# A change to a kernel

A Trainium2 kernel in raw Bass. Each change is traced through the code before it is run; then its result is given, and at the end why.

## The inputs

From the reference program:

~~~python
kernel_name = 'mk_gnn_ffn_d1_gnn_r16_01e7d6'
~~~

The reference program's inputs, by name, type and shape:

~~~text
x: float32 [625, 512]
src: int32 [10625]
dst: int32 [10625]
L0_gnn_eps: float32 []
L0_gnn_W1: float32 [512, 1024]
L0_gnn_b1: float32 [1024]
L0_gnn_g1: float32 [1024]
L0_gnn_be1: float32 [1024]
L0_gnn_W2: float32 [1024, 512]
L0_gnn_b2: float32 [512]
L0_gnn_g2: float32 [512]
L0_gnn_be2: float32 [512]
L0_ffn_Wr: float32 [512, 64]
L0_ffn_sWg: float32 [2, 512, 512]
L0_ffn_sWu: float32 [2, 512, 512]
L0_ffn_sWd: float32 [2, 512, 512]
L0_ffn_Wg: float32 [64, 512, 512]
L0_ffn_Wu: float32 [64, 512, 512]
L0_ffn_Wd: float32 [64, 512, 512]
~~~

## The kernel

This version passes the check below. Parts that the changes do not touch are left out, as marked.

~~~python
import concourse.bass as bass
from concourse import mybir
from contextlib import ExitStack
f32 = mybir.dt.float32
f32r = mybir.dt.float32r
bf16 = mybir.dt.bfloat16
i16 = mybir.dt.int16
i32 = mybir.dt.int32
u32 = mybir.dt.uint32
ALU = mybir.AluOpType
ACT = mybir.ActivationFunctionType
AX = mybir.AxisListType
def gnn_moe_kernel(nc, x_in, src_in, dst_in, eps_in, W1, b1, g1, be1, W2, b2, g2, be2,
                   Wr, sWg, sWu, sWd, Wg, Wu, Wd, out):
    N, D = x_in.shape
    NE = src_in.shape[0]
    H = W1.shape[1]
    E = Wg.shape[0]
# ... lines 19 to 21 left out
    P = 125
    T = N // P
    C = NE // P
    assert N == T * P and NE == C * P and D == 512 and H == 2 * D and E == 64
    KD = D // 128
    KH = H // 128
# ... lines 28 to 37 left out
    NP = 2 * HALF
# ... lines 39 to 43 left out
    MAXOV = 64
# ... lines 45 to 63 left out
    with ctx:
# ... lines 65 to 95 left out
        ident = m("ident", [128, 128], f32)
# ... lines 97 to 99 left out
        before = m("before", [P, P], bf16)
# ... lines 101 to 103 left out
        pidx = m("pidx", [128, 1], f32)
# ... lines 105 to 118 left out
        negm = m("negm", [P, T], f32)
        st6 = m("st6", [128, T, 6], f32)
        mv = m("mv", [128, T, 2], f32)
        veps = m("veps", [128, T], f32)
        vroot = m("vroot", [128, T], f32)
        rstd = m("rstd", [128, T], f32)
# ... lines 125 to 136 left out
        wr_f = m("wr_f", [128, KD, E], f32)
        cntL = m("cntL", [E, 128], f32)
        numL = m("numL", [E, 128], f32)
        iotaAB = m("iotaAB", [128, 2, 128], f32)
        x_sb = rX.place("x_sb", [P, T, D], f32)
        h0 = rH0.place("h0", [P, T, D], f32)
        rH0.rewind()
        xn = rH0.place("xn", [P, T, D], f32)
# ... lines 145 to 153 left out
        z2 = rAT.place("z2", [128, KD, NP], f32)
        lg = rAT.place("lg", [P, T, E + 2], f32)
# ... lines 156 to 158 left out
        kcol = rAT.place("kcol", [E, 4], f32)
        st4 = rAT.place("st4", [P, T, KD, 6], f32)
# ... lines 161 to 169 left out
        hT = rHT.place("hT", [128, KD, NP], f32)
        rHT.rewind()
        xnT = rHT.place("xnT", [128, KD, N], f32)
# ... lines 173 to 202 left out
        sw = [rOh.place(f"sw{i}", [128, KD, 512], f32) for i in range(3)]
# ... lines 204 to 213 left out
        gate = rRt.place("gate", [P, T, E], f32)
# ... lines 215 to 218 left out
        gates = rRt.place("gates", [128, E, 2], f32)
        cntb = rRt.place("cntb", [128, E], f32)
        rOh.at += 0
# ... lines 222 to 228 stand in the diff
        x_tab = nc.dram_tensor("x_tab", [N, D], f32, kind="Internal").ap()
        def sem(name):
            return ctx.enter_context(nc.semaphore(name))
        s_edges, s_x, s_vec, s_eps, s_wr = (sem(n) for n in
                                            ("edges_in", "x_in", "vectors_in", "eps_in", "router_in"))
        s_w1 = [sem(f"w1_in{i}") for i in range(2)]
        s_w2 = [sem(f"w2_in{i}") for i in range(2)]
        s_sw = [sem(f"shared_in{i}") for i in range(3)]
        s_ring = [sem(f"ring_in{i}") for i in range(NR)]
        s_pre = sem("prefilled")
        s_cst = sem("constants")
        s_v = sem("vector_step")
        s_a = sem("scalar_step")
        s_edgef, s_touch, s_rank, s_code, s_sel, s_col, s_round = (sem(n) for n in (
            "edges_float", "groups_touched", "chunk_ranks", "edge_codes", "chunk_choice", "chosen_columns", "rounds"))
        s_vecT, s_sm, s_vis, s_atc, s_h0, s_hi, s_lo, s_nrm, s_xs = (sem(n) for n in (
            "vectors_T", "group_onehots", "group_visited", "aT_copied", "h0_ready", "h0_rounded", "h0_rest", "norm_ready",
            "extra_round"))
        s_agg, s_hrow, s_hrT, s_hT = (sem(n) for n in ("aggregated", "h_rows", "h_rows_T", "hT_ready"))
        s_xagg, s_xrow, s_xT, s_hadd = (sem(n) for n in ("extra_aggregated", "extra_rows", "extra_rows_T", "hT_added"))
        s_colm, s_rep = sem("columns_ready"), sem("columns_spread")
# ... lines 250 to 256 stand in the diff
        s_oneh, s_prep, s_idx = sem("slot_onehot"), sem("slot_product"), sem("index_ready")
        s_ids, s_gts = sem("first_row_products"), sem("first_gates_ready")
        s_perm, s_moved, s_sorted = (sem(n) for n in ("order_matrix", "order_product", "sorted"))
        s_ovc, s_ovB, s_ov = sem("extra_cols"), sem("extra_spread"), sem("extra_ready")
        s_lv = sem("extra_step")
        s_acc, s_acc0 = sem("base_sum"), sem("first_sum")
        s_sg, s_su, s_sd = sem("shared_gate"), sem("shared_up"), sem("shared_down")
        s_ssilu, s_smul, s_sy = sem("shared_silu"), sem("shared_h"), sem("shared_added")
        s_g, s_u, s_th, s_d, s_tx = (sem(n) for n in ("gate_product", "up_product", "h_T", "down_product", "x_T"))
        s_silu, s_mul, s_hc, s_y = (sem(n) for n in ("silu_done", "h_done", "hT_copied", "y_ready"))
        s_xg = [sem(f"x_gathered{i}") for i in range(NX)]
        s_xc = sem("xT_copied")
        s_go = sem("indirect_let_through")
        s_scat = sem("y_added")
        s_base = sem("base_added")
# ... lines 272 to 286 left out
        def pieces(i):
            r, j = items[i]
            return PIECES if r < 2 and j >= PARTED else 1
        uses = [sum(pieces(i) for i in range(s, len(items), NR)) for s in range(NR)]
        def slot_of(r, j):
            return item_of[r, j] % NR
        def landed(r, j):
            i = item_of[r, j]
            return 16 * sum(pieces(a) for a in range(i % NR, i + 1, NR))
# ... lines 296 to 299 left out
        unit_at = {0: units[GAP]}
        late = units[GAP + 1:]
        free = [j for j in range(FIXED, FIXED + E - LAST - NBIG) if j not in (SPREAD + 4, SPREAD + 5)]
# ... lines 303 to 308 stand in the diff
            sp.dma_start(dst_i[:], dst_in.rearrange("(c p) -> c p", p=P)).then_inc(s_edges, 16)
            sp.dma_start(src_i[:], src_in.rearrange("(c p) -> c p", p=P)).then_inc(s_edges, 16)
            for a, b in PARTS:
                sp.dma_start(x_sb[a:b, :, :], x_in.rearrange("(t p) d -> p t d", p=P)[a:b, :, :]).then_inc(s_x, 16)
            for i in range(2):
                sp.dma_start(w1[i][:], w1_of[i]).then_inc(s_w1[i], 16)
            for i in range(2):
                sp.dma_start(w2[i][:], w2_of[i]).then_inc(s_w2[i], 16)
            for r in range(3):
                sp.dma_start(sw[r][:], shared[r][0]).then_inc(s_sw[r], 16)
            done = (s_g, s_u, s_d)
            number = {j: j for j in range(FIXED)}
            for i, (r, j) in enumerate(items):
                if i == 4:
                    sp.wait_ge(s_hT, T)
                if i == 8:
                    sp.wait_ge(s_z, KH)
                if i == 10:
# ... lines 327 to 336 stand in the diff
                    r0, j0 = items[i - NR]
                    sp.wait_ge(done[r0], j0 + 1)
                if j not in number:
                    if j == FIXED:
                        sp.wait_ge(s_sorted, 1)
                    number[j] = sp.value_load(order[0:1, RANK[j]:RANK[j] + 1], min_val=0, max_val=E - 1)
                if r == 2 and CAPS[j] == BIG:
                    sp.dma_start(ring[i % NR][:].rearrange("p (h b) n -> p h b n", h=2),
                                 down_pairs[number[j]]).then_inc(s_ring[i % NR], 16)
                else:
                    n = KD // pieces(i)
                    for k in range(0, KD, n):
                        sp.dma_start(ring[i % NR][:, k:k + n, :],
                                     experts[r][number[j]][:, k:k + n, :]).then_inc(s_ring[i % NR], 16)
            sp.wait_ge(s_ov, 1)
            total = sp.value_load(ovrow[0:1, 2 * MAXOV:2 * MAXOV + 1], min_val=0, max_val=MAXOV)
            with sp.If(total > 0):
                with sp.Fori(0, total) as o:
                    e = sp.value_load(ovrow[0:1, bass.ds(o + MAXOV, 1)], min_val=0, max_val=E - 1)
                    sp.wait_ge(s_d, o + E)
                    for r in range(2):
                        sp.dma_start(ring[r][:], experts[r][e]).then_inc(s_ring[r], 16)
                    sp.dma_start(ring[2][:].rearrange("p (h b) n -> p h b n", h=2), down_pairs[e]).then_inc(s_ring[2], 16)
            sp.wait_ge(s_base, 32)
            sp.wait_ge(s_scat, 16 * E)
        @block.gpsimd
        def _(pool):
            g = nc.gpsimd
            imp = dict(allow_small_or_imprecise_dtypes=True)
            g.iota(grp_lo[:], pattern=[[G, NG]], base=0, channel_multiplier=0, **imp).then_inc(s_cst, 1)
            g.iota(grp_hi[:], pattern=[[G, NG]], base=G, channel_multiplier=0, **imp).then_inc(s_cst, 1)
            g.memset(before[:], 1.0).then_inc(s_cst, 1)
            pool.wait_ge(s_cst, 3)
            g.affine_select(out=before[:], in_=before[:], compare_op=ALU.is_gt, fill=0.0, base=0,
                            pattern=[[1, P]], channel_multiplier=-1).then_inc(s_cst, 1)
            g.memset(ones_b[:], 1.0).then_inc(s_cst, 1)
            g.iota(iota_u[:], pattern=[[1, U]], base=-int(FAR), channel_multiplier=0, **imp).then_inc(s_cst, 1)
            g.iota(grp_of[:], pattern=[[G, NG], [0, U]], base=0, channel_multiplier=0, **imp).then_inc(s_cst, 1)
            g.iota(iota_s[:], pattern=[[1, P]], base=-P, channel_multiplier=0).then_inc(s_cst, 1)
            g.iota(iota_m[:], pattern=[[0, U], [1000, T], [1, G]], base=1000, channel_multiplier=0).then_inc(s_cst, 1)
            g.iota(steps[:], pattern=[[U, XROUNDS]], base=U, channel_multiplier=0, **imp).then_inc(s_cst, 1)
            g.memset(ident[:], 0.0).then_inc(s_cst, 1)
            pool.wait_ge(s_cst, 11)
            g.affine_select(out=ident[:], in_=ident[:], compare_op=ALU.not_equal, fill=1.0, base=0,
                            pattern=[[-1, 128]], channel_multiplier=1).then_inc(s_cst, 1)
            g.iota(pidx[:], pattern=[[0, 1]], base=0, channel_multiplier=1, **imp).then_inc(s_cst, 1)
            g.memset(zrows[:], 0.0).then_inc(s_cst, 1)
            pool.wait_ge(s_cst, 14)
            full = N // 128
            rest = full * 128 + EVEN
            g.dma_start(out[0:full * 128, :].rearrange("(t p) d -> p t d", p=128),
                        zrows[:].unsqueeze(1).broadcast_to([128, full, D])).then_inc(s_pre, 16)
            g.dma_start(out[full * 128:rest, :], zrows[0:EVEN, :]).then_inc(s_pre, 16)
            g.dma_start(out[rest:N, :], zrows[0:N - rest, :]).then_inc(s_pre, 16)
            g.memset(ones_f[:], 1.0).then_inc(s_cst, 1)
            g.iota(iotaAB[:, 0, :], pattern=[[0, 2], [1, BIG]], base=-int(FAR), channel_multiplier=0,
                   **imp).then_inc(s_cst, 1)
            g.iota(iotaAB[:, 1, :], pattern=[[0, 4], [1, SMALL]], base=BIG - int(FAR), channel_multiplier=0,
                   **imp).then_inc(s_cst, 1)
            g.iota(ntok[:], pattern=[[P, T]], base=-2 * int(FAR), channel_multiplier=1, **imp).then_inc(s_cst, 1)
            g.iota(gid[:, :, :, 0], pattern=[[128, T], [0, E]], base=0, channel_multiplier=0, **imp).then_inc(s_cst, 1)
            g.iota(gid[:, :, :, 1], pattern=[[P - 128, T], [0, E]], base=0, channel_multiplier=1, **imp).then_inc(s_cst, 1)
# ... lines 399 to 439 left out
            total = pool.value_load(ovrow[0:1, 2 * MAXOV:2 * MAXOV + 1], min_val=0, max_val=MAXOV)
# ... lines 441 to 453 left out
        def _(act):
            sc = nc.scalar
            at = 0
            for v, k in ((b1, KH), (g1, KH), (be1, KH), (b2, KD), (g2, KD), (be2, KD)):
# ... lines 458 to 464 stand in the diff
                              ACT.Copy).then_inc(s_atc, 1)
                sc.activation(out_t[:, 4, :, :], ps[0:P, q + 1, 0:P].rearrange("p (t d) -> p t d", t=T),
                              ACT.Copy).then_inc(s_atc, 1)
# ... lines 468 to 472 left out
            def hT_copy(b):
                act.wait_ge(s_hrT, b + 1)
                sc.activation(hT[:, :, b * P:(b + 1) * P],
                              ps[:, 6 + b % 2, 0:KD * P].rearrange("p (k n) -> p k n", k=KD), ACT.Copy).then_inc(s_hT, 1)
            def spread(b):
                for g in range(b * GB, (b + 1) * GB):
                    if g >= NREP:
                        act.wait_ge(s_sm, g - NREP + 1)
                    sc.activation(rep[g % NREP][:], col_m[:, g * U:(g + 1) * U].unsqueeze(2).broadcast_to([P, U, P]),
                                  ACT.Copy).then_inc(s_rep, 1)
# ... lines 483 to 487 left out
            sc.activation(vroot[0:P, :], veps[0:P, :], ACT.Sqrt).then_inc(s_root, 1)
            act.wait_ge(s_nrm, 1)
            for t in range(T):
                sc.activation(h0_hi[:, t, :], x_sb[:, t, :], ACT.Identity, bias=negm[:, t:t + 1],
                              scale=rstd[0:P, t:t + 1]).then_inc(s_hi, 1)
                sc.activation(h0[:, t, :], x_sb[:, t, :], ACT.Identity, bias=negm[:, t:t + 1],
                              scale=rstd[0:P, t:t + 1]).then_inc(s_h0, 1)
# ... lines 495 to 516 left out
            def z_copy(i, dst, bias):
                act.wait_ge(s_z, i + 1)
                q = 2 * (i % 2)
                sc.activation(dst.rearrange("p (h n) -> p h n", h=2), ps[:, q:q + 2, 0:HALF], ACT.Identity,
                              bias=vcols[:, bias:bias + 1]).then_inc(s_zc, 1)
            act.wait_ge(s_vecT, 2)
            act.wait_ge(s_agg, T)
            z_copy(0, zb[:, 0, :], 0)
            for f in range(KH):
                act.wait_ge(s_var, 2 + f)
                sc.activation(vroot[:, 0:1], veps[:, 0:1], ACT.Sqrt).then_inc(s_root, 1)
                if f + 1 < KH:
                    if f >= 1:
                        act.wait_ge(s_r, f)
                    z_copy(f + 1, zb[:, (f + 1) % 2, :], f + 1)
# ... lines 532 to 569 stand in the diff
                              ACT.Silu).then_inc(s_ssilu, 1)
            def unit(e, n):
                if n < NGU:
                    shared_silu(e * NGU + n)
                if e + 1 < NS:
                    if n == NGU - 1:
                        act.dma_start(sw[0][:], shared[0][e + 1]).then_inc(s_sw[0], 16)
                    if n == NGU:
                        act.wait_ge(s_su, NGU * (e + 1))
                        act.dma_start(sw[1][:], shared[1][e + 1]).then_inc(s_sw[1], 16)
                    if n == NPIECE - 1:
                        act.wait_ge(s_sd, T * (e + 1))
                        act.dma_start(sw[2][:], shared[2][e + 1]).then_inc(s_sw[2], 16)
            def x_copy(j, h, rows):
# ... lines 584 to 586 left out
                sc.activation(xT[h][:, :, 0:rows], ps[:, 4, 0:KD * rows].rearrange("p (k n) -> p k n", k=KD),
                              ACT.Copy).then_inc(s_xc, 1)
            def silu(j, h, wide):
# ... lines 590 to 595 left out
                sc.activation(o, i, ACT.Silu).then_inc(s_silu, 1)
            def h_copy(j, wide):
                act.wait_ge(s_th, j + 1)
                sc.activation(hTj[:, 0:wide], ps[:, 2, 0:wide], ACT.Copy).then_inc(s_hc, 1)
# ... lines 600 to 634 left out
        def _(dve):
            v = nc.vector
            n_v = [0]
            def link(ins):
                n_v[0] += 1
                ins.then_inc(s_v, 1)
# ... lines 641 to 648 left out
            dve.wait_ge(s_cst, 2)
            link(v.tensor_scalar(touchf[:], grp_hi[:], cmin[:], None, ALU.is_gt))
            v.scalar_tensor_tensor(touch[:], grp_lo[:], cmax[:], touchf[:], ALU.is_le, ALU.mult).then_inc(s_touch, 1)
# ... lines 652 to 654 left out
            v.scalar_tensor_tensor(src_s[:], src_t[:], -float(P), srcf[:], ALU.mult, ALU.add).then_inc(s_code, 1)
            v.scalar_tensor_tensor(code_m[:], src_t[:], 1000.0, dstf[:], ALU.mult, ALU.add).then_inc(s_code, 1)
# ... lines 657 to 660 left out
            dve.wait_ge(s_cst, 7)
# ... lines 662 to 666 left out
            def group_onehots(g, slot, spread):
# ... lines 668 to 672 left out
                else:
                    last = v.tensor_tensor(one_m[slot][:], iota_m[:], col_m[:, c].unsqueeze(2).broadcast_to([P, U, P]),
# ... lines 675 to 685 left out
            dve.wait_ge(s_cst, 9)
            def newton(n, m_):
                link(v.reciprocal(rstd[0:m_, 0:n], vroot[0:m_, 0:n]))
                link(v.tensor_tensor(vtmp[0:m_, 0:n], rstd[0:m_, 0:n], rstd[0:m_, 0:n], ALU.mult))
# ... lines 690 to 696 stand in the diff
                link(v.memset(marks[:, T:T + 1], 0.0))
                for t in range(T):
                    v.bn_aggr(mv[0:P, t, :], st6[0:P, t, :] if pieces is None else
                              pieces[:, t, :, :].rearrange("p d s -> p (d s)"))
                link(v.memset(marks[:, T:T + 1], 0.0))
# ... lines 702 to 714 stand in the diff
            link(v.tensor_reduce(most[:, 0:1], ps[0:1, 6, 64:64 + NG], axis=AX.X, op=ALU.max))
            link(v.tensor_scalar(more[:], steps[:], most[:, 0:1], None, ALU.is_lt))
            link(v.tensor_reduce(most[:, 1:2], more[:], axis=AX.X, op=ALU.add))
# ... lines 718 to 724 stand in the diff
            def h_rows(b):
                dve.wait_ge(s_agg, b + 1)
                if b >= 2:
                    dve.wait_ge(s_hrT, b - 1)
                v.scalar_tensor_tensor(hrow[b % 2][:], h0[:, b, :], eps1[:], ps[0:P, 4 + b % 2, :], ALU.mult,
                                       ALU.add).then_inc(s_hrow, 1)
# ... lines 731 to 746 left out
            v.memset(hT[:, :, (T - 1) * P:NP], 0.0).then_inc(s_hadd, 1)
# ... lines 748 to 750 left out
            with dve.If(more_rounds > 0):
                with dve.Fori(0, more_rounds) as o:
# ... lines 753 to 758 left out
                    for b in range(T):
# ... lines 760 to 767 left out
                        block = hT[:, :, b * P:(b + 1) * P]
                        v.tensor_tensor(block, block, ps[:, 7, 0:KD * P].rearrange("p (k n) -> p k n", k=KD),
                                        ALU.add).then_inc(s_hadd, 1)
            dve.wait_ge(s_hadd, 1)
            dve.wait_ge(s_hrT, T)
            block = hT[:, :, (T - 1) * P:N]
# ... lines 774 to 779 stand in the diff
                link(v.bn_stats(st6[:, 1, :], z[:, HALF:N]))
                link(v.bn_aggr(mv[:, 0, :], st6[:, 0:2, :].rearrange("p a b -> p (a b)")))
                v.tensor_scalar(veps[:, 0:1], mv[:, 0, 1:2], EPS, None, ALU.add).then_inc(s_var, 1)
            def bn_scale(i, gam, bet):
                dve.wait_ge(s_root, i + 2)
                newton(1, 128)
                link(v.tensor_tensor(bscale[:, i:i + 1], rstd[:, 0:1], vcols[:, gam:gam + 1], ALU.mult))
                link(v.tensor_tensor(vtmp[:, 0:1], mv[:, 0, 0:1], bscale[:, i:i + 1], ALU.mult))
                v.tensor_tensor(bshift[:, i:i + 1], vcols[:, bet:bet + 1], vtmp[:, 0:1], ALU.subtract).then_inc(s_sc, 1)
            bn_stats_of(zb[:, 0, :], 0)
            for f in range(KH):
                bn_scale(f, KH + f, 2 * KH + f)
# ... lines 792 to 827 stand in the diff
                            ALU.subtract).then_inc(s_shift, 1)
            link(v.memset(top8[:, :, TOPK:8], NEG))
            for t in range(T):
                ins = v.match_replace(lmark[:, t, :], top8[:, t, :], lg[:, t, :], -NEG)
            link(ins)
            v.tensor_scalar(maskb[:], lmark[:, :, 0:E], 1.0e38, None, ALU.is_gt).then_inc(s_mask, 1)
            dve.wait_ge(s_mask, 1)
            link(v.tensor_scalar(unm[:], lmark[:, :, 0:E], 1.0e38, None, ALU.is_le))
            dve.wait_ge(s_cst, 20)
            left = lg[:, :, 0:E]
            def gates_of_all():
                dve.wait_ge(s_exp, 1)
                link(v.tensor_tensor(gate[:], gate[:], maskb[:], ALU.mult))
                link(v.tensor_reduce(rsum[:, 0, :], gate[:], axis=AX.X, op=ALU.add))
                link(v.reciprocal(rsum[:, 1, :], rsum[:, 0, :]))
                link(v.tensor_tensor(gate[:], gate[:], rsum[:, 1, :].unsqueeze(2).broadcast_to([P, T, E]), ALU.mult))
                link(v.tensor_copy(gid[:, :, :, 2], gate[:]))
                link(v.tensor_tensor(left, gate[:], gid[:, :, :, 2], ALU.subtract))
# ... lines 846 to 864 left out
            def slot_onehot(e):
# ... lines 866 to 870 left out
                v.tensor_tensor(onehot[e % 2][:].rearrange("p t a c -> p t (a c)")[:, :, 0:n],
                                iotaAB[0:P, :, :].rearrange("p a c -> p (a c)")[:, 0:n].unsqueeze(1).broadcast_to([P, T, n]),
                                slotv[:, :, at[e]].broadcast_to([P, T, n]), ALU.is_equal).then_inc(s_oneh, 1)
            def sort_keys():
                link(v.tensor_scalar(key[:], cntb[0:E, :], float(E), None, ALU.mult))
                link(v.memset(key[:, 0:FIXED], 1.0e6))
                link(v.scalar_tensor_tensor(key[:], iotaAB[0:E, 0, 0:E], -1.0, key[:], ALU.mult, ALU.add))
                link(v.tensor_tensor(keyd[:], key[:], ident[0:E, 0:E], ALU.mult))
                link(v.tensor_reduce(kcol[:, 0:1], keyd[:], axis=AX.X, op=ALU.add))
                link(v.tensor_scalar(keyd[:], key[:], kcol[:, 0:1], None, ALU.is_gt))
                link(v.tensor_reduce(kcol[:, 1:2], keyd[:], axis=AX.X, op=ALU.add))
                link(v.tensor_scalar(kcol[:, 1:2], kcol[:, 1:2], -FAR, None, ALU.add))
# ... lines 883 to 890 stand in the diff
                v.tensor_copy(orderB[:], ps[:, 6, E:2 * E])
                v.tensor_copy(cntS[:], ps[:, 6, 0:E]).then_inc(s_sorted, 1)
            rows = ps[:, 7, 0:16].rearrange("p (a c) -> p a c", a=2)
# ... lines 894 to 927 left out
            def extra_columns():
# ... lines 929 to 937 left out
                for r in range(3):
                    v.tensor_scalar(diag[:, r, :], ident[0:MAXOV, 0:MAXOV], ocol[:, r:r + 1], None,
                                    ALU.mult).then_inc(s_ovc, 1)
            def extra_rows():
# ... lines 942 to 945 left out
                v.tensor_copy(ovrow[:, 2 * MAXOV:2 * MAXOV + 1], incl[0:1, E - 1:E]).then_inc(s_ov, 1)
            def mult(j, h, ga, gb, wide):
# ... lines 948 to 952 left out
                last = v.scalar_tensor_tensor(o, o, ga, u, ALU.mult, ALU.mult)
                if wide > AW:
                    last = v.scalar_tensor_tensor(hs[h][:, AW:wide], hs[h][:, AW:wide], gb, ps[:, 1, AW:wide],
                                                  ALU.mult, ALU.mult)
                last.then_inc(s_mul, 1)
            def unit(e, n):
                if n < NGU:
# ... lines 960 to 964 left out
                    v.tensor_tensor(part, part, ps[:, 6, 0:PART[h]], ALU.mult).then_inc(s_smul, 1)
                else:
                    t = n - NGU
# ... lines 968 to 974 stand in the diff
            slot_onehot(0)
            first_indices(0)
            slot_onehot(1)
# ... lines 978 to 980 left out
            unit(*units[1])
            slot_onehot(2)
            first_gates(0)
# ... lines 984 to 989 stand in the diff
            sort_keys()
# ... lines 991 to 998 stand in the diff
                if j + AHEAD + 2 < E:
                    slot_onehot(j + AHEAD + 2)
                mult(j, j % 2, gates[:, j, 0:1], gates[:, j, 1:2], WIDE[j])
# ... lines 1002 to 1015 left out
            total = dve.value_load(ovrow[0:1, 2 * MAXOV:2 * MAXOV + 1], min_val=0, max_val=MAXOV)
            with dve.If(total > 0):
                with dve.Fori(0, total) as o:
# ... lines 1019 to 1027 left out
                    v.tensor_tensor(onehot[0][:, :, 0, :], iotaAB[0:P, 0:1, :].broadcast_to([P, T, 128]),
                                    lsv[:].unsqueeze(2).broadcast_to([P, T, 128]), ALU.is_equal).then_inc(s_oneh, 1)
# ... lines 1030 to 1036 left out
        def _(pe):
            t_ = nc.tensor
            pe.wait_ge(s_touch, 1)
            pe.wait_ge(s_cst, 5)
            t_.matmul(ps[0:C, 6, 0:NG], before[0:C, 0:C], touch[:], start=True, stop=True)
            t_.matmul(ps[:, 6, 64:64 + NG], ones_b[0:C, :], touch[:], start=True, stop=True).then_inc(s_rank, 1)
# ... lines 1043 to 1058 left out
            def aggregate(from_aT, bank, done):
# ... lines 1060 to 1063 left out
                last.then_inc(done, 1)
            def block_aggregate(b):
# ... lines 1066 to 1068 left out
                if b >= 2:
                    pe.wait_ge(s_hrow, b - 1)
                aggregate(aT[b % 2], 4 + b % 2, s_agg)
            def row_transposes(rows, bank, done):
                for k in range(KD):
                    last = t_.transpose(ps[:, bank, k * P:(k + 1) * P], rows[:, k * 128:(k + 1) * 128], ident[0:P, 0:P])
                last.then_inc(done, 1)
            def block_transposes(b):
                pe.wait_ge(s_hrow, b + 1)
# ... lines 1078 to 1086 left out
            pe.wait_ge(s_cst, 12)
            t_.transpose(ps[:, 7, 0:NVEC], vrows[:], ident[0:NVEC, 0:NVEC]).then_inc(s_vecT, 1)
            t_.matmul(ps[0:P, 7, 300:301], ones_row[:], eps_sb[:], start=True, stop=True).then_inc(s_vecT, 1)
# ... lines 1090 to 1101 left out
            with pe.If(more_rounds > 0):
                with pe.Fori(0, more_rounds) as o:
# ... lines 1104 to 1106 left out
                    for b in range(T):
# ... lines 1108 to 1112 left out
                        pe.wait_ge(s_hrow, T - 1)
                        pe.wait_ge(s_hadd, o * T + (b + 1))
                        aggregate(aT[1], 5, s_xagg)
                        pe.wait_ge(s_xrow, o * T + (b + 1))
                        row_transposes(hrow[1], 7, s_xT)
                pe.wait_ge(s_hadd, more_rounds * T + 1)
# ... lines 1119 to 1124 stand in the diff
                if f % 4 == 0:
                    pe.wait_ge(s_w1[buf], 16)
                if f >= 2:
                    pe.wait_ge(s_zc, f - 1)
                q = 2 * (f % 2)
                col = (f % 4) * 128
                for k in range(KD):
                    for h in range(2):
                        last = t_.matmul(ps[:, q + h, 0:HALF], w1[buf][:, k, col:col + 128], halves(hT, k)[h],
                                         start=(k == 0), stop=(k == KD - 1))
                last.then_inc(s_z, 1)
            def z2_product(d, ks):
                q = 2 * (d % 2)
                col = d * 128
                for k in ks:
                    if d == 0:
                        if k % KD == 0:
                            pe.wait_ge(s_w2[k // KD], 16)
                        pe.wait_ge(s_r, k + 1)
                    for h in range(2):
                        last = t_.matmul(ps[:, q + h, 0:HALF], w2[k // KD][:, k % KD, col:col + 128], halves(r1, k)[h],
                                         start=(k == 0), stop=(k == KH - 1))
# ... lines 1147 to 1158 stand in the diff
            z2_product(0, range(0, KH - 2))
            pe.wait_ge(s_zc, KH)
# ... lines 1161 to 1201 stand in the diff
                for t in range(T):
                    for s in range(t + 1):
                        t_.matmul(ps[0:P, 7, t * E:(t + 1) * E], before[:] if s == t else ones_b[:, 0:P],
                                  maskb[:, s, :], start=(s == 0), stop=(s == t))
                for s in range(T):
                    last = t_.matmul(ps[:, 7, T * E:(T + 1) * E], ones_b[:], maskb[:, s, :], start=(s == 0),
                                     stop=(s == T - 1))
                last.then_inc(s_pos, 1)
            def slot_product(e):
# ... lines 1211 to 1214 left out
                for a in range(2 if CAPS[e] > BIG else 1):
                    for t in range(T):
                        last = t_.matmul(ps[:, 7, 8 * a:8 * a + 5], onehot[e % 2][:, t, a, :],
# ... lines 1218 to 1220 left out
            def first_product(e, lo, hi, done):
                for a in range(2):
                    for t in range(T):
                        last = t_.matmul(ps[:, 7, 8 * a + lo:8 * a + hi], onehot[e][:, t, a, :], gid[:, t, e, lo:hi],
                                         start=(t == 0), stop=(t == T - 1))
                last.then_inc(done, 1)
# ... lines 1227 to 1235 left out
                else:
                    pe.wait_ge(s_gts, e)
                first_product(e, 2, 5, s_prep)
# ... lines 1239 to 1245 stand in the diff
                if n < NGU:
                    i = e * NGU + n
                    f, h = n // 2, n % 2
# ... lines 1249 to 1252 left out
                else:
                    shared_down(e, n - NGU)
            def shared_gate(e, n, i, f, h, c0):
# ... lines 1256 to 1266 stand in the diff
                last.then_inc(s_sg, 1)
            def shared_up(e, n, i, f, h, c0):
                if n == 0:
                    pe.wait_ge(s_sw[1], 16 * (e + 1))
                if i >= 1:
                    pe.wait_ge(s_smul, i)
                for k in range(KD):
                    last = t_.matmul(ps[:, 6, 0:PART[h]], sw[1][:, k, f * 128:(f + 1) * 128],
                                     xnT[:, k, c0:c0 + PART[h]], start=(k == 0), stop=(k == KD - 1))
                last.then_inc(s_su, 1)
            def shared_down(e, t):
                if t == 0:
                    pe.wait_ge(s_sw[2], 16 * (e + 1))
# ... lines 1280 to 1306 left out
            def tiled(bank, big, small, w, done):
                if small is not None:
                    small_tiles(bank, small, w)
                big_tiles(bank, big, w).then_inc(done, 1)
# ... lines 1311 to 1340 left out
            def order_products():
                pe.wait_ge(s_perm, 3)
                pe.wait_ge(s_smul, GAP + 1)
                for i, lhs in enumerate((cntL, numL)):
                    last = t_.matmul(ps[:, 6, i * E:(i + 1) * E], lhs[:], perm[:], start=True, stop=True)
                last.then_inc(s_moved, 1)
            def weights(r, j):
# ... lines 1348 to 1353 stand in the diff
            unit(*units[1], parts=(0,))
            first_rows(1)
            unit(*units[1], parts=(1,))
# ... lines 1357 to 1435 left out
~~~

## The check

Each version is built for the chip and then run in the instruction-level simulator with its race detector on. The run must end, and the outputs must be finite and agree with the reference within bounds. A version can fail by a data race, a semaphore race, a deadlock, NaN or inf, wrong values, a read of memory that it has not written, or a refusal by the build. The simulator fills memory that was never written with NaN and refuses most reads of bytes that still belong to an earlier tile.

## Change 1, to the kernel above

~~~diff
--- before.py
+++ after.py
@@ -222,7 +222,7 @@
         scratch = rOh.place("scratch", [128, 3, E], f32)
         extra, incl, cmp64 = (scratch[:, i, :] for i in range(3))
         over = incl
-        ones_f = m("ones_f", [MAXOV, 128], f32)
+        ones_f = m("ones_f", [128, 128], f32)
         diag = rMisc.place("diag", [MAXOV, 3, MAXOV], f32)
         offb = rMisc.place("offb", [128, MAXOV], f32)
         ps = ctx.enter_context(nc.psum_tensor("ps", [128, 8, 512], f32))
@@ -250,7 +250,8 @@
         s_var, s_root = sem("variance"), sem("root")
         s_z, s_zc, s_sc, s_r = (sem(n) for n in ("z_product", "z_copied", "bn_scale", "relu_done"))
         s_h2T, s_x1 = sem("h2_T"), sem("x1_piece")
-        s_xn, s_xnp, s_xnT = sem("xn_tile"), sem("xn_T"), sem("xnT_ready")
+        s_xn, s_xna, s_xnp, s_xnT = sem("xn_tile"), sem("xn_tile_scalar"), sem("xn_T"), sem("xnT_ready")
+        s_wsum, s_wc, s_x1p, s_x1c = sem("router_sums"), sem("router_centred"), sem("x1_T"), sem("x1T_copied")
         s_xtab, s_lg, s_lgc = sem("x_tab_out"), sem("logits"), sem("logits_copied")
         s_shift, s_exp, s_mask, s_pos, s_route = (sem(n) for n in (
             "logits_less_max", "exps", "mask", "positions", "routed"))
@@ -303,6 +304,12 @@
         unit_at.update({free[i * len(free) // len(late)]: u for i, u in enumerate(late)})
         AFTER = min(j for j in unit_at if j > SPREAD + 5)
         assert max(unit_at) < BASE_AFTER
+        DT = 2
+        def xn_ready(engine, t):
+            if t < DT:
+                engine.wait_ge(s_xn, t + 1)
+            else:
+                engine.wait_ge(s_xna, t - DT + 1)
         block = ctx.enter_context(nc.Block())
         @block.sync
         def _(sp):
@@ -327,10 +334,10 @@
                     sp.wait_ge(s_z, KH + KD)
                 if i == 12:
                     for t in range(T):
-                        sp.wait_ge(s_xn, t + 1)
+                        xn_ready(sp, t)
                         for a, b in PARTS:
                             sp.dma_start(x_tab[t * P + a:t * P + b, :], xn[a:b, t, :]).then_inc(s_xtab, 16)
-                    sp.wait_ge(s_acc, 1)
+                    sp.wait_ge(s_acc, T)
                     sp.wait_ge(s_xnp, T)
                     sp.wait_ge(s_xtab, 32 * T)
                 if i >= NR:
@@ -458,7 +465,7 @@
                 act.dma_start(vrows[at:at + k, :], v.rearrange("(k p) -> k p", p=128)).then_inc(s_vec, 16)
                 at += k
             act.dma_start(eps_sb[:], eps_in).then_inc(s_eps, 16)
-            act.dma_start(wr_f[:], Wr.rearrange("(p k) e -> p k e", p=128)).then_inc(s_wr, 16)
+            act.dma_start(wr_f[:], Wr.rearrange("(k p) e -> p k e", p=128)).then_inc(s_wr, 16)
             def at_copy(b, into, q):
                 out_t = aT[into].rearrange("p t (g d) -> p g t d", g=GB)
                 sc.activation(out_t[:, 0:4, :, :], ps[0:P, q, 0:4 * P].rearrange("p (g t d) -> p g t d", g=4, t=T),
@@ -532,38 +539,60 @@
                 act.wait_ge(s_sc, f + 1)
                 sc.activation(r1[:, f, :], zb[:, f % 2, :], ACT.Relu, bias=bshift[:, f:f + 1],
                               scale=bscale[:, f:f + 1]).then_inc(s_r, 1)
+            def x1_copy(d):
+                q = 2 * (d % 2)
+                act.wait_ge(s_x1p, d + 1)
+                sc.activation(xnT[:, d, 0:4 * P], ps[:, q, 0:4 * P], ACT.Copy)
+                sc.activation(xnT[:, d, 4 * P:N], ps[:, q + 1, 0:P], ACT.Copy).then_inc(s_x1c, 1)
             act.wait_ge(s_sc, KH)
             z_copy(KH, z2[:, 0, :], 3 * KH)
             for d in range(KD):
                 i = KH + d
                 act.wait_ge(s_var, 2 + i)
                 sc.activation(vroot[:, 0:1], veps[:, 0:1], ACT.Sqrt).then_inc(s_root, 1)
-                if d + 1 < KD:
-                    z_copy(i + 1, z2[:, d + 1, :], 3 * KH + d + 1)
+                if d == 0:
+                    z_copy(i + 1, z2[:, 1, :], 3 * KH + 1)
+                if d == KD - 1:
+                    x1_copy(2)
                 act.wait_ge(s_sc, i + 1)
                 sc.activation(z2[:, d, :], z2[:, d, :], ACT.Relu, bias=bshift[:, i:i + 1],
                               scale=bscale[:, i:i + 1]).then_inc(s_r, 1)
+                if 1 <= d < KD - 1:
+                    z_copy(i + 1, z2[:, d + 1, :], 3 * KH + d + 1)
+                if d == KD - 2:
+                    x1_copy(0)
+                    x1_copy(1)
+            x1_copy(KD - 1)
             act.wait_ge(s_var, 2 + KH + KD)
             sc.activation(vroot[0:P, :], veps[0:P, :], ACT.Sqrt).then_inc(s_root, 1)
+            act.wait_ge(s_lg, 1)
+            sc.activation(lg[:, :, 0:E], ps[0:P, 7, 128:128 + T * E].rearrange("p (t e) -> p t e", t=T),
+                          ACT.Copy).then_inc(s_lgc, 1)
+            def xn_tile(t):
+                sc.activation(xn[:, t, :].rearrange("p (k c) -> p k c", k=KD),
+                              x_sb[:, t, :].rearrange("p (c k) -> p k c", k=KD), ACT.Identity, bias=negm[:, t:t + 1],
+                              scale=rstd[0:P, t:t + 1]).then_inc(s_xna, 1)
             def xn_copy(t):
                 act.wait_ge(s_xnp, t + 1)
                 sc.activation(xnT[:, :, t * P:(t + 1) * P],
                               ps[:, t % 2, 0:KD * P].rearrange("p (k n) -> p k n", k=KD), ACT.Copy).then_inc(s_xnT, 1)
-            def lg_copy(t):
-                act.wait_ge(s_lg, t + 1)
-                sc.activation(lg[:, t, 0:E], ps[0:P, 2 + t, 0:E], ACT.Copy).then_inc(s_lgc, 1)
-            xn_copy(0)
-            for t in range(1, T):
+            act.wait_ge(s_nrm, 2)
+            xn_tile(DT)
+            for t in range(DT + 1):
                 xn_copy(t)
-                lg_copy(t - 1)
-            lg_copy(T - 1)
+            for t in range(DT + 1, T):
+                xn_tile(t)
             act.wait_ge(s_shift, 1)
-            sc.activation(gate[:], gate[:], ACT.Exp).then_inc(s_exp, 1)
+            for t in range(T):
+                last = sc.activation(gate[:, t, :], gate[:, t, :], ACT.Exp, scale=rstd[0:P, t:t + 1])
+            last.then_inc(s_exp, 1)
+            for t in range(DT + 1, T):
+                xn_copy(t)
             def shared_silu(i):
                 e, f, h = i // NGU, i % NGU // 2, i % 2
                 act.wait_ge(s_sg, i + 1)
                 if i == 0:
-                    act.wait_ge(s_acc, 1)
+                    act.wait_ge(s_x1, KD)
                 if i == NGU:
                     act.wait_ge(s_sd, T)
                 sc.activation(hsT[:, f, h * HALF:h * HALF + PART[h]], ps[:, 5, 0:PART[h]],
@@ -690,7 +719,7 @@
                 link(v.tensor_tensor(vtmp[0:m_, 0:n], vtmp[0:m_, 0:n], veps[0:m_, 0:n], ALU.mult))
                 link(v.tensor_scalar(vtmp[0:m_, 0:n], vtmp[0:m_, 0:n], -0.5, 1.5, ALU.mult, ALU.add))
                 link(v.tensor_tensor(rstd[0:m_, 0:n], rstd[0:m_, 0:n], vtmp[0:m_, 0:n], ALU.mult))
-            def layernorm(dst, src, roots, done, pieces=None, split=False):
+            def layernorm(dst, src, roots, done, pieces=None):
                 if pieces is None:
                     for t in range(T):
                         v.bn_stats(st6[0:P, t, :], src[:, t, :])
@@ -702,13 +731,12 @@
                 v.tensor_scalar(veps[0:P, :], mv[0:P, :, 1], EPS, None, ALU.add).then_inc(s_var, 1)
                 dve.wait_ge(s_root, roots)
                 newton(T, P)
+                v.scalar_tensor_tensor(negm[:], mv[0:P, :, 0], -1.0, rstd[0:P, :], ALU.mult, ALU.mult).then_inc(s_nrm, 1)
                 if done is None:
                     return
-                for t in range(T):
-                    o, i = dst[:, t, :], src[:, t, :]
-                    if split:
-                        o, i = o.rearrange("p (k c) -> p k c", k=KD), i.rearrange("p (c k) -> p k c", k=KD)
-                    v.tensor_scalar(o, i, mv[0:P, t, 0:1], rstd[0:P, t:t + 1],
+                for t in range(DT):
+                    v.tensor_scalar(dst[:, t, :].rearrange("p (k c) -> p k c", k=KD),
+                                    src[:, t, :].rearrange("p (c k) -> p k c", k=KD), mv[0:P, t, 0:1], rstd[0:P, t:t + 1],
                                     ALU.subtract, ALU.mult).then_inc(done, 1)
             block_onehots(0)
             dve.wait_ge(s_cst, 10)
@@ -718,7 +746,6 @@
             v.tensor_copy(rounds_i[:], most[:, 1:2]).then_inc(s_round, 1)
             dve.wait_ge(s_x, 32)
             layernorm(None, x_sb, 1, None)
-            v.scalar_tensor_tensor(negm[:], mv[0:P, :, 0], -1.0, rstd[0:P, :], ALU.mult, ALU.mult).then_inc(s_nrm, 1)
             dve.wait_ge(s_vecT, 2)
             v.tensor_copy(vcols[:], ps[:, 7, 0:3 * (KH + KD)])
             link(v.tensor_scalar(eps1[:], ps[0:P, 7, 300:301], 1.0, None, ALU.add))
@@ -774,6 +801,9 @@
             v.tensor_tensor(block, block, ps[:, 6 + (T - 1) % 2, 0:KD * P].rearrange("p (k n) -> p k n", k=KD),
                             ALU.add).then_inc(s_hT, 1)
             v.tensor_tensor(x_sb[:], x_sb[:], h0[:], ALU.add).then_inc(s_acc0, 1)
+            dve.wait_ge(s_wsum, 1)
+            v.scalar_tensor_tensor(wr_f[:], ps[:, 5, 0:E].unsqueeze(1).broadcast_to([128, KD, E]), -1.0 / D, wr_f[:],
+                                   ALU.mult, ALU.add).then_inc(s_wc, 1)
             def bn_stats_of(z, i):
                 dve.wait_ge(s_zc, i + 1)
                 v.bn_stats(st6[:, 0, :], z[:, 0:HALF])
@@ -792,36 +822,34 @@
                 if f + 1 < KH:
                     bn_stats_of(zb[:, (f + 1) % 2, :], f + 1)
             def x1_piece(d):
-                q = 4 + 2 * (d % 2)
                 dve.wait_ge(s_h2T, d + 1)
                 if d == 0:
                     dve.wait_ge(s_acc0, 1)
                 v.tensor_tensor(x_sb[:, 0:4, d * 128:(d + 1) * 128], x_sb[:, 0:4, d * 128:(d + 1) * 128],
-                                ps[0:P, q, :].rearrange("p (t n) -> p t n", t=4), ALU.add)
+                                ps[0:P, 4 + d % 2, :].rearrange("p (t n) -> p t n", t=4), ALU.add)
                 v.tensor_tensor(x_sb[:, 4, d * 128:(d + 1) * 128], x_sb[:, 4, d * 128:(d + 1) * 128],
-                                ps[0:P, q + 1, 0:128], ALU.add).then_inc(s_x1, 1)
+                                ps[0:P, 6, d % 2 * 128:(d % 2 + 1) * 128], ALU.add).then_inc(s_x1, 1)
                 dve.wait_ge(s_x1, d + 1)
                 for t in range(T):
                     v.bn_stats(st4[:, t, d, :], x_sb[:, t, d * 128:(d + 1) * 128])
-            bn_stats_of(z2[:, 0, :], KH)
+            NEG = -3.0e38
+            v.memset(lg[:, :, E:E + 2], NEG)
             for d in range(KD):
+                bn_stats_of(z2[:, d, :], KH + d)
                 bn_scale(KH + d, 3 * KH + KD + d, 3 * KH + 2 * KD + d)
-                if d + 1 < KD:
-                    bn_stats_of(z2[:, d + 1, :], KH + d + 1)
-                if d >= 1:
+                if 1 <= d < KD - 1:
                     x1_piece(d - 1)
+                if d == KD - 2:
+                    x1_piece(d)
             x1_piece(KD - 1)
             dve.wait_ge(s_x1, KD)
-            layernorm(xn, x_sb, 2 + KH + KD, s_xn, st4, split=True)
-            dve.wait_ge(s_xn, T)
+            layernorm(xn, x_sb, 2 + KH + KD, s_xn, st4)
+            def add_normed(t):
+                xn_ready(dve, t)
+                xs = x_sb[:, t, :].rearrange("p (c k) -> p k c", k=KD)
+                v.tensor_tensor(xs, xs, xn[:, t, :].rearrange("p (k c) -> p k c", k=KD), ALU.add).then_inc(s_acc, 1)
+            dve.wait_ge(s_lgc, 1)
             for t in range(T):
-                xs = x_sb[:, t, :].rearrange("p (c k) -> p k c", k=KD)
-                ins = v.tensor_tensor(xs, xs, xn[:, t, :].rearrange("p (k c) -> p k c", k=KD), ALU.add)
-            ins.then_inc(s_acc, 1)
-            NEG = -3.0e38
-            v.memset(lg[:, :, E:E + 2], NEG)
-            for t in range(T):
-                dve.wait_ge(s_lgc, t + 1)
                 ins = v.max(top8[:, t, :], lg[:, t, 0:E])
             link(ins)
             v.tensor_tensor(gate[:], lg[:, :, 0:E], top8[:, :, 0:1].broadcast_to([P, T, E]),
@@ -883,8 +911,8 @@
                 v.tensor_scalar(perm[:], iotaAB[0:E, 0, 0:E], kcol[:, 1:2], None, ALU.is_equal).then_inc(s_perm, 1)
                 link(v.tensor_tensor(keyd[:], cntb[0:E, :], ident[0:E, 0:E], ALU.mult))
                 link(v.tensor_reduce(kcol[:, 2:3], keyd[:], axis=AX.X, op=ALU.add))
-                v.tensor_scalar(cntL[:], ones_f[:], kcol[:, 2:3], None, ALU.mult).then_inc(s_perm, 1)
-                v.tensor_scalar(numL[:], ones_f[:], pidx[0:E, :], None, ALU.mult).then_inc(s_perm, 1)
+                v.tensor_scalar(cntL[:], ones_f[0:E, :], kcol[:, 2:3], None, ALU.mult).then_inc(s_perm, 1)
+                v.tensor_scalar(numL[:], ones_f[0:E, :], pidx[0:E, :], None, ALU.mult).then_inc(s_perm, 1)
             def take_sorted():
                 dve.wait_ge(s_moved, 1)
                 v.tensor_copy(order[:], ps[0:1, 6, E:2 * E])
@@ -968,7 +996,7 @@
                     i = e * T + t
                     dve.wait_ge(s_sd, i + 1)
                     if i == 0:
-                        dve.wait_ge(s_acc, 1)
+                        dve.wait_ge(s_acc, T)
                     if i >= T:
                         dve.wait_ge(s_sy, i - T + 1)
                     v.tensor_tensor(x_sb[:, t, :], x_sb[:, t, :], ps[0:P, 5, :], ALU.add).then_inc(s_sy, 1)
@@ -984,6 +1012,8 @@
             first_gates(1)
             indices(2)
             slot_onehot(3)
+            add_normed(0)
+            add_normed(1)
             mult(0, 0, gates[:, 0, 0:1], gates[:, 0, 1:2], WIDE[0])
             slot_onehot(4)
             fill_slots(FIXED, E)
@@ -991,8 +1021,11 @@
             indices(AHEAD)
             slot_onehot(AHEAD + 2)
             unit(*unit_at[0])
+            add_normed(2)
+            add_normed(3)
             take_sorted()
             load_order(FIXED)
+            add_normed(4)
             for j in range(1, E):
                 if j + AHEAD < E:
                     indices(j + AHEAD)
@@ -1119,6 +1152,12 @@
             block_transposes(T - 1)
             def halves(t, k):
                 return [t[:, k, 0:HALF], t[:, k, HALF:NP]]
+            pe.wait_ge(s_wr, 16)
+            pe.wait_ge(s_cst, 15)
+            pe.wait_ge(s_hrow, T)
+            for k in range(KD):
+                last = t_.matmul(ps[:, 5, 0:E], ones_f[:], wr_f[:, k, :], start=(k == 0), stop=(k == KD - 1))
+            last.then_inc(s_wsum, 1)
             pe.wait_ge(s_hT, T)
             for f in range(KH):
                 buf = f // 4
@@ -1147,12 +1186,14 @@
                 if ks[-1] == KH - 1:
                     last.then_inc(s_z, 1)
             def h2_transpose(d):
-                q = 4 + 2 * (d % 2)
                 pe.wait_ge(s_r, KH + d + 1)
                 if d >= 2:
                     pe.wait_ge(s_x1, d - 1)
                 for t in range(T):
-                    last = t_.transpose(ps[0:P, q + t // 4, (t % 4) * 128:(t % 4 + 1) * 128],
+                    bank, col = (4 + d % 2, t) if t < 4 else (6, d % 2)
+                    if t == 4 and d >= 1:
+                        pe.wait_ge(s_x1, d)
+                    last = t_.transpose(ps[0:P, bank, col * 128:(col + 1) * 128],
                                         z2[:, d, t * P:(t + 1) * P], ident[:])
                 last.then_inc(s_h2T, 1)
             pe.wait_ge(s_zc, KH - 1)
@@ -1161,41 +1202,61 @@
             z2_product(1, range(0, KH - 2))
             z2_product(0, range(KH - 2, KH))
             z2_product(1, range(KH - 2, KH))
-            for d in range(2, KD):
-                pe.wait_ge(s_zc, KH + d - 1)
-                z2_product(d, range(KH))
-                h2_transpose(d - 2)
+            pe.wait_ge(s_zc, KH + 1)
+            z2_product(2, range(0, 5))
+            h2_transpose(0)
+            z2_product(2, range(5, KH))
+            h2_transpose(1)
+            pe.wait_ge(s_zc, KH + 2)
+            z2_product(3, range(0, 6))
+            h2_transpose(2)
+            z2_product(3, range(6, KH))
+            pe.wait_ge(s_sw[0], 16)
             def keep_warm(n):
                 for _ in range(n):
-                    t_.matmul(ps[:, 0, :], ident[:], hT[:, 0, 0:512], start=True, stop=True)
-            pe.wait_ge(s_zc, KH + KD - 1)
+                    t_.matmul(ps[:, 4, :], ident[:], sw[0][:, 0, :], start=True, stop=True)
+            def x1_transpose(d):
+                q = 2 * (d % 2)
+                pe.wait_ge(s_x1, d + 1)
+                pe.wait_ge(s_zc, KH + 3 + d % 2)
+                if d >= 2:
+                    pe.wait_ge(s_x1c, d - 1)
+                for t in range(T):
+                    last = t_.transpose(ps[:, q + t // 4, t % 4 * P:(t % 4 + 1) * P], x_sb[:, t, d * 128:(d + 1) * 128],
+                                        ident[0:P, 0:P])
+                last.then_inc(s_x1p, 1)
+            def logits(d):
+                pe.wait_ge(s_x1c, d + 1)
+                if d == 0:
+                    pe.wait_ge(s_wc, 1)
+                for t in range(T):
+                    last = t_.matmul(ps[0:P, 7, 128 + t * E:128 + (t + 1) * E], xnT[:, d, t * P:(t + 1) * P],
+                                     wr_f[:, d, :], start=(d == 0 and t == 0), stop=(d == KD - 1 and t == T - 1))
+                if d == KD - 1:
+                    last.then_inc(s_lg, 1)
+            x1_transpose(0)
+            x1_transpose(1)
+            logits(0)
+            x1_transpose(2)
+            logits(1)
+            logits(2)
             keep_warm(2)
-            h2_transpose(KD - 2)
-            keep_warm(3)
             h2_transpose(KD - 1)
-            keep_warm(5)
-            pe.wait_ge(s_zc, KH + KD)
+            keep_warm(2)
+            x1_transpose(3)
+            keep_warm(1)
+            logits(3)
+            keep_warm(4)
             def xn_transpose(t):
-                pe.wait_ge(s_xn, t + 1)
+                xn_ready(pe, t)
                 if t >= 2:
                     pe.wait_ge(s_xnT, t - 1)
                 for k in range(KD):
                     last = t_.transpose(ps[:, t % 2, k * P:(k + 1) * P], xn[:, t, k * 128:(k + 1) * 128],
                                         ident[0:P, 0:P])
                 last.then_inc(s_xnp, 1)
-            def logits(t):
-                pe.wait_ge(s_xnT, t + 1)
-                for k in range(KD):
-                    last = t_.matmul(ps[0:P, 2 + t, 0:E], xnT[:, k, t * P:(t + 1) * P], wr_f[:, k, :],
-                                     start=(k == 0), stop=(k == KD - 1))
-                last.then_inc(s_lg, 1)
-            xn_transpose(0)
-            pe.wait_ge(s_wr, 16)
-            pe.wait_ge(s_x1, KD)
-            for t in range(1, T):
+            for t in range(DT + 1):
                 xn_transpose(t)
-                logits(t - 1)
-            logits(T - 1)
             def positions():
                 pe.wait_ge(s_cst, 20)
                 pe.wait_ge(s_mask, 1)
@@ -1239,7 +1300,7 @@
             def extra_spread():
                 pe.wait_ge(s_ovc, 3)
                 for r in range(3):
-                    last = t_.matmul(ps[:, 6, r * MAXOV:(r + 1) * MAXOV], ones_f[:], diag[:, r, :],
+                    last = t_.matmul(ps[:, 6, r * MAXOV:(r + 1) * MAXOV], ones_f[0:MAXOV, :], diag[:, r, :],
                                      start=True, stop=True)
                 last.then_inc(s_ovB, 1)
             def unit(e, n, parts=(0, 1)):
@@ -1256,11 +1317,13 @@
                 if n == 0:
                     pe.wait_ge(s_sw[0], 16 * (e + 1))
                 if i == 0:
-                    pe.wait_ge(s_lgc, T)
+                    pe.wait_ge(s_xnT, DT + 1)
                 elif n == 0:
                     pe.wait_ge(s_sy, T * e)
                 else:
                     pe.wait_ge(s_ssilu, i)
+                if i == 1:
+                    pe.wait_ge(s_xnT, T)
                 for k in range(KD):
                     last = t_.matmul(ps[:, 5, 0:PART[h]], sw[0][:, k, f * 128:(f + 1) * 128],
                                      xnT[:, k, c0:c0 + PART[h]], start=(k == 0), stop=(k == KD - 1))
@@ -1348,6 +1411,8 @@
                 pe.wait_ge(s_ring[slot_of(r, j)], landed(r, j))
                 return ring[slot_of(r, j)]
             unit(*units[0], parts=(0,))
+            for t in range(DT + 1, T):
+                xn_transpose(t)
             positions()
             unit(*units[0], parts=(1,))
             first_rows(0)
~~~

### Trace

1. Hunks in order.
 - `ones_f` grows to [128,128].
 - New semaphores `s_xna, s_wsum, s_wc, s_x1p, s_x1c`.
 - `xn_ready` splits tiles: 0 and 1 on `s_xn`, 2 to 4 on `s_xna`.
 - SP uses it and waits `s_acc` T at item 12.
 - `wr_f` is loaded "(k p)".
 - Act: `x1_copy`, a single logits copy from bank 7, `xn_tile`, exp with `scale=rstd`, later `xn_copy`, and a weaker wait in `shared_silu`.
 - DVE: `negm` inside `layernorm`, centred `wr_f`, new banks in `x1_piece`, early `lg` memset, `add_normed` moved late, slices of `ones_f`.
 - PE: column sums in bank 5, interleaved `z2_product`, `h2_transpose` into banks 4, 5 and 6, `keep_warm` from `sw[0]` into bank 4, `x1_transpose`, `logits(d)` in bank 7, xn transposes 3 and 4 after the first shared product.

2. Mathematics. Is the router equal to the old one? `ones_f` times `wr_f`, summed over k, puts each column sum on all 128 partitions; times -1/D and added, it centres the columns. x1 times centred W equals (x1 - mean) times W, the logits divided by rstd. rstd is positive, so the top-k per token stands, and `gate` less max times `rstd` restores the exponent. `x1_transpose(d)` takes natural columns d*128.., matching "(k p)". xn keeps its permuted order for the experts. The values agree.

3. Column sums. `s_cst` 15: counting the Pool increments, ident's select is 12, pidx 13, zrows 14, ones_f 15. `s_wr` 16 covers `wr_f`. Bank 5 was last read by `h_rows(3)`; `s_hrow` T covers it, and extra rounds end at `s_hadd`. The DVE reads bank 5 once in `wr_f`'s update; the next PE write there is `h2_transpose(1)`, which waits `s_r` KH+2, following later DVE work. `logits(0)` waits `s_wc`. Closed.

4. Bank 6 in `h2_transpose`. d=1, t=4 writes columns 128:256 while `x1_piece(0)` may read 0:128 of that bank. `pe.wait_ge(s_x1, d)` with d=1 comes first. For d=2, `s_x1` 1 frees bank 4 and `s_x1` 2 frees bank 6. For d=3, `s_x1` 2 and then 3. At d=0 bank 6 was last read by the DVE's final hT add, covered by `s_hT` T. Closed.

5. Does the z2 interleave deadlock? Act d=0: root, z_copy(KH+1), relu gives `s_r` KH+1. PE runs product 2 k 0..4, h2(0), finishes product 2, then h2(1), which needs `s_r` KH+2 and `s_x1` 1. DVE d=1 does stats, scale, `x1_piece(0)`; h2(0) is already available. Act's z_copy(KH+2) needs product 2, which precedes h2(1). For d=2 the DVE gives the scale, Act gives `s_r` KH+3, PE does h2(2) after `x1_piece(1)`, then product 3 ends; z_copy(KH+3) follows. DVE `x1_piece(2)` needs h2(2) only. Act x1_copy(0), (1) need x1_transpose 0 and 1, whose waits are `s_x1` 1 and 2, `s_zc` KH+3 and KH+4: all met. Act d=3 waits `s_var` 2+KH+3, then copies x1(2) after PE logits(0) and x1_transpose(2). h2(3), x1_piece(3), x1_transpose(3), x1_copy(3), logits(3) follow. No cycle. `s_var` and `s_root` totals are 1+12+1=14=2+KH+KD.

6. Banks 0 to 3. x1_transpose(d) fills q and q+1, 500 columns in q. z2 row 2 was read from bank 0 by z_copy with count KH+3, row 3 from bank 2 with KH+4. d=2 waits `s_x1c` 1, d=3 waits 2. xn_transpose(0) follows logits(3), whose `s_x1c` 4 covers every copy. Closed.

7. `xnT` shares storage with `hT`. x1_copy(0) writes it after `s_x1p` 1, issued behind all z products; by the Trainium skill on TensorE, matmuls start and complete in program order. `keep_warm` no longer reads hT but `sw[0]`, after `s_sw[0]` 16. The xn_copy writes over x1's transpose follow logits(3). Its bank 4 output follows `s_x1` 3, so x1_piece(2) is done.

8. Logits accumulation. Only d=0, t=0 has start; T groups sit in bank 7, columns 128:448. The Trainium skill's PSUM page says the first start clears the bits of the whole bank on the written quadrants, and later writes without it overwrite where clear. M=125 covers four quadrants every time. Between d=0 and d=3 nothing else on PE writes bank 7: x1 transposes use 0-3, h2(3) uses 5 and 6, `keep_warm` 4. So the sums hold. `positions` overwrites after `s_mask`, which follows `s_lgc`.

9. xn tiles. Act `xn_tile` reads `negm` and `rstd` after `s_nrm` 2; the first inc comes from the first layernorm, moved into the function before `return`. rstd is linked before `negm` reads it. xn overlays h0, dead since `s_acc0`. `add_normed(t)` modifies x_sb tile t after the reader's `s_xna` or `s_xn`; PE's reads ended before `s_lg`, ahead of `s_lgc`.

10. Late xn transposes. t=3 uses bank 1 after `s_xnT` 2, t=4 bank 0 after 3. The first shared product, h=0, needs about 313 of 375 ready columns after `s_xnT` 3; i=1 waits `s_xnT` T. Act: copies 0 to 2, tiles 3 and 4, `s_shift`, exp, copies 3 and 4. PE issues transposes 3 and 4 before `positions`, so `s_mask` holds nothing back. `unit(*units[1])` precedes the expert products, so bank 0 is free for them.

11. Relaxed `shared_silu` wait: does anything under hsT depend on `s_acc`? Act has already passed `s_nrm` 2 and `s_shift`, which cover the DVE's reads of st4 and the statistics. The DVE read of xn is no longer covered, but the old wait did not cover the x_tab DMA's read of xn either, so hsT is not under xn.

12. `s_acc` T at SP item 12. add_normed(4) comes after `take_sorted` and `load_order`. These need mult(0), order products and `s_smul` GAP+1; expert 0 needs the first items and x_tab, which SP writes before waiting `s_acc`. Twelve items are already issued. The PE order around `order_products` is left out. Shared down units wait `s_acc` T, and GAP+1 counts only gate units, so they come later.

13. Early `lg` memset: lg is placed after z2 in rAT, and st4 behind it is already written in this phase; the lines between are left out. `ones_f[0:E, :]` and `[0:MAXOV, :]` keep 64 partitions, and the bytes per partition do not grow.

14. Weighing: no fault is met. The riskiest access is the DVE's read of bank 6 against the next h2 transpose, closed by `pe.wait_ge(s_x1, d)`; next is the delayed `s_acc` for a hang in left-out order. The forecast is a pass.

Verdict before the run: it passes the check (chance of passing: 81 in 100).

### Result

The version passed the check. It also gave the right result on a Trainium2 chip.

## Why change 1 passed

A near version failed with a data race:

~~~text
RaceCondition: Single-core race (core 0)
WRITE(x_sb_95) without proper synchronization with prior op READ(x_sb_95) which is PE instruction #364, but this WRITE is only synchronized with PE instructions through #358.
Prior Instruction I-7082 :  PE Matmult wait:S[x1T_copied]>=1 out=[dt.float32@ps_set:[[4096, 128], [1, 125]]] in=[dt.float32@ident_49_set:[[128, 125], [1, 125]], dt.float32@x_sb_95_set+256:[[2560, 125], [1, 128]]] start_tensor_calc=True stop_tensor_calc=True is_transpose=True tile_size=(128, 128) tile_position=(0, 0) 
[cut]
~~~

From that version to this one:

~~~diff
--- before.py
+++ after.py
@@ -838,5 +838,5 @@
                 bn_stats_of(z2[:, d, :], KH + d)
                 bn_scale(KH + d, 3 * KH + KD + d, 3 * KH + 2 * KD + d)
-                if d >= 1:
+                if 1 <= d < KD - 1:
                     x1_piece(d - 1)
                 if d == KD - 2:
~~~

`x1_transpose(d)` reads columns `d * 128:(d + 1) * 128` of `x_sb`, and its only wait for the writes to them is `s_x1` at `d + 1`. This is safe only if `x1_piece(d)` is the last write to those columns until the transposes have finished.

The loop calls piece 0 at d=1, pieces 1 and 2 at d=2, nothing at d=3, and piece 3 after the loop. `if 1 <= d < KD - 1:` keeps each piece to one call. The next write to those columns is `add_normed`, behind `s_lgc`. That follows `s_lg`, so all x1 transposes have finished.

In the near version `if d >= 1:` also ran `x1_piece(2)` at d=3, after `if d == KD - 2:` had already run it at d=2. The repeat waits only for `s_h2T` at 3, which was already met. It adds into columns 256:384 while `x1_transpose(2)` may be reading them.

The message names PE #364, reading `x_sb_95_set+256` with `wait:S[x1T_copied]>=1`: the d=2 transpose. It does not name the writer; the second `x1_piece(2)` is the likely one, ordered only through PE #358.

The rule comes from the code and the message: a signalled slice that another engine reads must not be rewritten before that reader is waited for. By the code the repeat would also add the term twice and make `s_x1` count one too high.

The trace in hindsight. The forecast was right. Step 5 came closest to deciding it: it placed pieces 0, 1, 2 and 3 in the order of the waits. It asked only about deadlock and never whether a piece could run twice, or rewrite `x_sb` under `x1_transpose`. Step 9 gave the later half, that `add_normed` follows `s_lg`. Step 10's "about 313 of 375 ready columns", step 11's "hsT is not under xn", step 12's order around `order_products` and step 13's placement of `st4` behind `lg` rested on left-out lines or inference. The pass settles, for the simulator, the possible hang from the later `s_acc` and the relaxed `shared_silu` wait; the correct chip run supports the values there.

To carry over. When loop iterations of an in-place update are regrouped under several conditions, list the index of every call and check that each occurs once, because a repeat rewrites a slice whose reader was already released by the semaphore.
